# A change to a kernel

A Trainium2 kernel in Tile. Each change is traced through the code before it is run; then its result is given, and at the end why.

## The inputs

From the reference program:

~~~python
kernel_name = 'mk_seq_postln_d1_jaxref_r8_3449e5'
~~~

The reference program's inputs, by name, type and shape:

~~~text
L0_attn_x: float32 [2, 1024, 256]
L0_attn_Wq: float32 [256, 256]
L0_attn_Wk: float32 [256, 64]
L0_attn_Wv: float32 [256, 64]
L0_attn_Wo: float32 [256, 256]
L0_ffn_router_w: float32 [8, 256]
L0_ffn_gate_up_proj: float32 [8, 256, 1024]
L0_ffn_down_proj: float32 [8, 512, 256]
L0_ffn_shared_gate_w: float32 [256, 512]
L0_ffn_shared_up_w: float32 [256, 512]
L0_ffn_shared_down_w: float32 [512, 256]
~~~

## The kernel

This version passes the check below. Parts that the changes do not touch are left out, as marked.

~~~python
from contextlib import ExitStack
import concourse.bass as bass
import concourse.tile as tile
from concourse import mybir
from concourse.bass import ts
from concourse.masks import make_identity
from concourse._compat import with_exitstack
F32 = mybir.dt.float32
I32 = mybir.dt.int32
AF = mybir.ActivationFunctionType
ALU = mybir.AluOpType
AX = mybir.AxisListType
PSUM = bass.MemoryType.PSUM
P = 128
N_HEAD = 16
N_KV = 4
REP = N_HEAD // N_KV
HD = 16
PAD = 32
ROW_POS = 0
ROW_MAX = 1
ROW_HEAD = 16
EPS = 1e-5
MASKED = -3.0e38
LEAD = 10
MANUAL = {
# ... lines 27 to 32 left out
def alibi_slopes():
    start = 2.0 ** (-(2.0 ** (-(4 - 3))))
    return [start * start**i for i in range(N_KV)]
# ... lines 36 to 51 left out
):
    nc = tc.nc
    B, T, C = x.shape
    E, _, F2 = gate_up.shape
    FF = F2 // 2
    KC = C // P
    FC = FF // P
    QT = T // P
    NTT = B * QT
    TB = 512
    TPB = TB // P
    HALF = N_KV // 2
    OWN = 2
    NO = NTT - OWN
    QU = 4
    QP = P // QU
    SLOTS = E * OWN * P
    MORE = NO * P
    ROW = C + 4
    NUM, WT = C, C + 1
    GROUPS = [(0, QT), (QT + TPB, TPB), (QT, TPB)]
# ... lines 73 to 75 left out
    const = ctx.enter_context(tc.tile_pool(name="const", bufs=1))
    stat = ctx.enter_context(tc.tile_pool(name="stat", bufs=4))
    attn_scope = ExitStack()
    acon = attn_scope.enter_context(tc.tile_pool(name="acon", bufs=1))
    xs = const.tile([P, NTT, ROW], F32, tag="xs", name="xs")
    wq_raw = acon.tile([P, KC, C], F32, tag="wq_raw", name="wq_raw")
    wk_raw = acon.tile([P, KC, N_KV * HD], F32, tag="wk_raw", name="wk_raw")
    wv_sb = acon.tile([P, KC, N_KV * HD], F32, tag="wv", name="wv_sb")
    wo_sb = acon.tile([P, KC, C], F32, tag="wo", name="wo_sb")
    rw_raw = acon.tile([E, C], F32, tag="rw_raw", name="rw_raw")
# ... lines 86 to 93 left out
    sh_gu = const.tile([P, KC, F2], F32, tag="sh_gu", name="sh_gu")
    sh_d = const.tile([P, FC, C], F32, tag="sh_d", name="sh_d")
    mnegs = []
    for i in range(2):
        m = acon.tile([P, REP, N_KV, PAD], F32, tag=f"mneg{i}", name=f"mneg{i}")
        nc.gpsimd.memset(m, 0.0)
        mnegs.append(m)
    ident = const.tile([P, P], F32, tag="ident", name="ident")
    make_identity(nc, ident)
    neg_half = const.tile([P, 1], F32, tag="neg_half", name="neg_half")
    nc.gpsimd.memset(neg_half, -0.5)
    wq_r = acon.tile([P, KC, REP, N_KV, HD], F32, tag="wq_r", name="wq_r")
    wk_pad = acon.tile([P, KC, N_KV, PAD], F32, tag="wk_pad", name="wk_pad")
# ... lines 107 to 117 left out
    rowsel = acon.tile([P, 2], F32, tag="rowsel", name="rowsel")
    qbias = acon.tile([P, 1], F32, tag="qbias", name="qbias")
    slopes = acon.tile([P, N_KV], F32, tag="slopes", name="slopes")
# ... lines 121 to 127 left out
    kaug = acon.tile([P, T], F32, tag="kaug", name="kaug")
# ... lines 129 to 132 left out
    causal = acon.tile([P, P], F32, tag="causal", name="causal")
# ... lines 134 to 144 left out
    for b in range(B):
        v = acon.tile([P, QT, N_KV, PAD], F32, tag=f"v{b}", name=f"v_{b}")
# ... lines 147 to 149 left out
    iota_e = const.tile([P, E], F32, tag="iota_e", name="iota_e")
# ... lines 151 to 153 left out
    ones = const.tile([P, P], F32, tag="ones", name="ones")
    nc.gpsimd.memset(ones, 1.0)
    before = const.tile([P, P], F32, tag="before", name="before")
# ... lines 157 to 165 left out
    hot = const.tile([P, NTT, E], F32, tag="hot", name="hot")
    top = const.tile([P, NTT], F32, tag="top", name="top")
    first_e = const.tile([P, NTT], F32, tag="first_e", name="first_e")
    rank_f = const.tile([P, NTT], F32, tag="rank_f", name="rank_f")
    slots = const.tile([P, NTT], I32, tag="slots", name="slots")
    slots2 = const.tile([P, NTT], I32, tag="slots2", name="slots2")
    cum = const.tile([P, NTT + 1, E], F32, tag="cum", name="cum")
    nc.gpsimd.memset(cum[:, 0], 0.0)
    more_e = const.tile([P, NO * QU], I32, tag="more_e", name="more_e")
    how_many = const.tile([P, 1], I32, tag="how_many", name="how_many")
    x1T = const.tile([P, KC, NTT * P], F32, tag="x1T", name="x1T")
    rwT = acon.tile([P, KC, E], F32, tag="rwT", name="rwT")
    logits = const.tile([P, NTT, E], F32, tag="logits", name="logits")
# ... lines 179 to 182 left out
    more_xt = more_x.rearrange("(n p) c -> p n c", p=P)
# ... lines 184 to 187 left out
    def layernorm(t):
        st = stat.tile([P, nc.vector.BN_STATS_DIM], F32, tag="bn", name="bn")
        mv = stat.tile([P, nc.vector.BN_AGGR_DIM], F32, tag="mv", name="mv")
        rstd = stat.tile([P, 1], F32, tag="rstd", name="rstd")
        nc.vector.bn_stats(st, t)
        nc.vector.bn_aggr(mv, st)
        nc.vector.tensor_scalar_add(rstd, mv[:, 1:2], EPS)
        nc.gpsimd.tensor_tensor(rstd, rstd, neg_half, ALU.pow)
        return lambda: nc.vector.tensor_scalar(
            t, t, mv[:, 0:1], rstd, ALU.subtract, ALU.mult
        )
    def scatter(to, rows, index, last, group):
        inst = nc.gpsimd.indirect_dma_start(
            out=to,
            out_offset=bass.IndirectOffsetOnAxis(ap=index, axis=0),
            in_=rows,
            in_offset=None,
            bounds_check=last,
            oob_is_err=False,
        )
        tc.declare_no_dep(inst.ins, group=group, reason="rows differ")
        tc.add_to_no_dep_group(group, inst.ins)
    def scatter_x(tt):
        scatter(slot_x, xs[:, tt, :], slots[:, tt : tt + 1], SLOTS - 1, "x")
    def scatter_more(tt):
        scatter(more_x, xs[:, tt, :], slots2[:, tt : tt + 1], MORE - 1, "more")
    with (
        tc.tile_pool(name="xT", bufs=1) as xTp,
        tc.tile_pool(name="qk", bufs=2) as qkp,
        tc.tile_pool(name="probT", bufs=4) as ptp,
        tc.tile_pool(name="rowmax", bufs=2) as mp,
        tc.tile_pool(name="y", bufs=2) as yp,
        tc.tile_pool(name="rt", bufs=1) as rtp,
        tc.tile_pool(name="sh", bufs=1) as shp,
        tc.tile_pool(name="ps_st", bufs=6, space=PSUM) as ps_st,
        tc.tile_pool(name="ps_y", bufs=1, space=PSUM) as ps_y,
        tc.tile_pool(name="ps_m", bufs=1, space=PSUM) as ps_m,
        tc.manual_schedule(engines=MANUAL),
    ):
        qT, kT, xT = {}, {}, {}
        def pj_tile(name):
            return ps_m.tile([P, 512], F32, tag="m", name=name)
        def own_tiles(b, xTb):
            xT[b] = xTb
            kT[b] = qkp.tile([P, T], F32, tag="kT", name=f"kT_{b}")
            qT[b] = qkp.tile([P, REP, T], F32, tag="qT", name=f"qT_{b}")
        def other_rows(b, i, copy):
            copy(qT[b][:, :, i : i + 512], qbias.unsqueeze(2).broadcast_to([P, REP, 512]))
        def project(dst, b, w, cols):
            for c in range(KC):
                nc.tensor.matmul(
                    dst, lhsT=w(c), rhs=xT[b][:, c, cols], start=(c == 0), stop=(c == KC - 1)
                )
        def wq_of(m):
            return lambda c: wq_r[:, c, 2 * m : 2 * m + 2].rearrange("p r g d -> p (r g d)")
        def wk_of(c):
            return wk_pad[:, c].rearrange("p g d -> p (g d)")
        def bank(name):
            return ps_st.tile([P, 512], F32, tag="st", name=name)
        def turn_x(b, i):
            if b not in xT:
                xTb = ptp.tile([P, KC, T], F32, tag="pT", name=f"xT_{b}")
                own_tiles(b, xTb)
                for j in range(0, T, 512):
                    other_rows(b, j, nc.gpsimd.tensor_copy)
            for c in range(KC):
                tp = bank("xtp")
                for j in range(4):
                    nc.tensor.transpose(tp[:, ts(j, P)], xs[:, b * QT + i + j, ts(c, P)], ident)
                nc.scalar.copy(xT[b][:, c, i * P : (i + 4) * P], tp)
# ... lines 258 to 273 left out
        def do_q(b, i):
            cols = slice(i * P, (i + 4) * P)
            stage = ptp.tile([P, N_KV, 512], F32, tag="pT", name="q_all")[:, :2]
# ... lines 277 to 292 left out
        def projections():
            pieces = []
            for h, after in zip(halves, [*halves[1:], None]):
                if h != halves[0]:
                    pieces.append((14, lambda h=h: do_kv(*h)))
                if after:
                    pieces.append((4, lambda h=after: turn_x(*h)))
                pieces.append((14, lambda h=h: do_q(*h)))
            return pieces
        def first_projections():
            own_tiles(0, xTp.tile([P, KC, T], F32, tag="xT", name="xT_0"))
# ... lines 304 to 308 left out
            for c in range(KC):
                tp = bank("xtp0")
                for j in range(4):
                    nc.tensor.transpose(tp[:, ts(j, P)], xs[:, j, ts(c, P)], ident)
                nc.scalar.copy(xT[0][:, c, cols], tp)
            other_rows(0, 0, nc.scalar.copy)
            other_rows(0, 512, nc.gpsimd.tensor_copy)
# ... lines 316 to 319 left out
        def s_units(b, qt):
            units, done = [], 0
            while done <= qt:
                n = 4 if qt + 1 - done >= 4 else 2 if qt + 1 - done >= 2 else 1
                units = [(r, 4 // n, done, n) for r in range(0, REP, 4 // n)] + units
                done += n
            return [(b, qt, *u) for u in units]
        rowmax, parts = {}, {}
        def start_s(unit, h, j):
            b, qt, r0, nr, key, n = unit
            if (b, qt) not in rowmax:
# ... lines 331 to 333 left out
                rowmax[b, qt] = (
                    mp.tile([P, N_KV, REP, P], F32, tag="diag", name="diag"),
                    mp.tile([P, N_KV, REP, 4], F32, tag="past", name="past", bufs=6),
                )
                parts[b, qt] = {qt: 0}
            if key != qt:
                parts[b, qt].setdefault(key, len(parts[b, qt]))
            g = h * HALF + j
            rows = slice(g * PAD, (g + 1) * PAD)
            sp = bank("s_ps")
            return sp, [
                lambda r=r: nc.tensor.matmul(
                    sp[:, r * n * P : (r + 1) * n * P],
                    lhsT=qT[b][rows, r0 + r, ts(qt, P)],
                    rhs=kT[b][rows, key * P : (key + n) * P],
                    start=True,
                    stop=True,
                )
                for r in range(nr)
            ]
        def end_s(unit, h, sp, last):
            b, qt, r0, nr, key, n = unit
            diag, past = rowmax[b, qt]
# ... lines 357 to 371 left out
            for j in range(HALF):
                to, block = diag[:, h * HALF + j, heads], sp[j][:, :, past_n * P :]
                if j == 0:
                    bound = causal.unsqueeze(1).broadcast_to([P, nr, P])
                    nc.vector.tensor_tensor(to, block, bound, ALU.min)
                else:
                    nc.scalar.copy(to, block)
            if r0 + nr < REP or not last:
                return
            nc.gpsimd.affine_select(
# ... lines 382 to 389 left out
            for g in range(N_KV):
                chores.append(
                    (
                        slot + (1 if slot < 0 else 2),
                        (b, qt),
                        lambda g=g: nc.vector.tensor_reduce(
                            past[:, g, :, 0], diag[:, g], AX.X, ALU.max, negate=True
                        ),
# ... lines 398 to 400 left out
        def join_maxima(b, qt):
            for c in [c for c in chores if c[1] == (b, qt)]:
                chores.remove(c)
                c[2]()
            past = rowmax.pop((b, qt))[1]
            nc.vector.tensor_reduce(
                mnegs[qt % 2][:, :, :, ROW_MAX].rearrange("p r g -> p g r"),
                past[:, :, :, : len(parts[b, qt])],
                AX.X,
                ALU.min,
            )
        def spread_maxima(b, qt):
            mT = ps_m.tile([P, REP, P], F32, tag="m", name="mT")
            for r in range(REP):
                nc.tensor.transpose(
                    mT[:, r, :], mnegs[qt % 2][:, r].rearrange("p g d -> p (g d)"), ident
                )
            q = mp.tile([P, REP, P], F32, tag="qS", name="qS")
            nc.vector.tensor_add(q, qT[b][:, :, ts(qt, P)], mT)
            qS[b, qt] = q
            with_chore.add(slot)
        probs, yTs = {}, {}
        def start_t(b, qt, kt, h, j):
            g = h * HALF + j
            rows = slice(g * PAD, (g + 1) * PAD)
            tp = bank("t_ps")
            return tp, [
                lambda: nc.tensor.matmul(
                    tp,
                    lhsT=kT[b][rows, ts(kt, P)],
                    rhs=qS[b, qt][rows].rearrange("p r q -> p (r q)"),
                    start=True,
                    stop=True,
                )
            ]
        def end_t(b, qt, kt, h, tp):
            if (b, qt, kt) not in probs:
                if kt == qt:
                    p = ptp.tile([P, N_KV, 512], F32, tag="pD", name="pD", bufs=2)
                else:
                    p = ptp.tile([P, N_KV, 512], F32, tag="pT", name="pT")
# ... lines 442 to 457 left out
            )
            at(
                slot + (3 + h if qt >= 3 else 1),
                lambda: nc.scalar.activation(p, p, AF.Exp),
            )
        def product(b, qt, kt, start, stop, part=None):
            cols = slice(0, 512) if part is None else ts(part, 256)
            p = probs[b, qt, kt] if part == 0 else probs.pop((b, qt, kt))
            if start and part != 1:
                yTs[b, qt] = ps_y.tile([P, 512], F32, tag="y", name="yT")
            for g in range(N_KV):
                nc.tensor.matmul(
                    yTs[b, qt][g * PAD : (g + 1) * PAD, cols],
                    lhsT=vs[b][:, kt, g, :],
                    rhs=p[:, g, cols],
                    start=start and part != 1,
                    stop=stop and part != 0,
                )
            if stop and part != 0:
                posts.append([slot + (2 if s_queue and slot % 2 else 1), finish(b, qt)])
                posts[-1].append(next(posts[-1][1]))
        def small_tile(shape, name):
            if bursts_left:
                return ps_m.tile(shape, F32, tag="m", name=name)
            return ps_st.tile(shape, F32, tag="st", name=name)
        def finish(b, qt):
            tt = b * QT + qt
            y_raw = yp.tile([P, REP, P], F32, tag="y_raw", name="y_raw")
            y_n = yp.tile([P, N_KV, REP, HD], F32, tag="y_n", name="y_n")
            y_nT = yp.tile([P, KC, P], F32, tag="y_nT", name="y_nT")
# ... lines 488 to 493 left out
            rs = stat.tile([P, REP, N_KV], F32, tag="rs", name="rs")
# ... lines 495 to 499 left out
            )
            yield 1, 2 if s_queue else 1
            tp = small_tile([P, KC, P], "ytp")
            for c in range(KC):
# ... lines 504 to 514 left out
            with_chore.add(slot)
            norm = [lambda: norm.append(layernorm(xs[:, tt, :C]))]
            def go_on():
                if norm:
                    norm.pop()()
            if s_queue:
                with_chore.add(slot + 1)
                at(slot + 1, go_on)
                at(slot + 3, go_on)
                yield 1, 4
            else:
                go_on()
                go_on()
# ... lines 528 to 545 left out
        def route(k, spread):
            t0, n = GROUPS[k]
            k0 = sum(g[1] for g in GROUPS[:k])
            full = [P, n, E]
            ts_ = slice(t0, t0 + n)
# ... lines 551 to 564 left out
            for t in range(n):
                if spread and t % 2 == 0:
                    yield 0, 1
                nc.vector.tensor_add(cum[:, k0 + t + 1], cum[:, k0 + t], hot[:, t0 + t])
# ... lines 569 to 575 left out
            nc.tensor.matmul(
                rank2, lhsT=before, rhs=hot_.rearrange("p t e -> p (t e)"), start=True, stop=False
            )
            nc.tensor.matmul(
                rank2,
                lhsT=ones,
                rhs=cum[:, k0 : k0 + n].rearrange("p t e -> p (t e)"),
                start=False,
                stop=True,
            )
            place_f = rtp.tile([P, QT, E], F32, tag="place_f", name="place_f")[:, :n]
            slot_f = rtp.tile([P, QT], F32, tag="slot_f", name="slot_f")[:, :n]
            past_f = rtp.tile([P, QT], F32, tag="past_f", name="past_f")[:, :n]
# ... lines 589 to 592 left out
            nc.vector.tensor_scalar(
                past_f, rank_, float(OWN * P), float(SLOTS), ALU.is_ge, ALU.mult
            )
            nc.vector.tensor_scalar(first_, first_, float(E), float(OWN * P), ALU.add, ALU.mult)
            nc.vector.tensor_add(slot_f, rank_, first_)
            nc.vector.tensor_add(slot_f, slot_f, past_f)
# ... lines 599 to 603 left out
        def shared_pieces(tb):
            h = []
            def gate_and_up(f):
                if not h:
                    while chores:
                        chores.pop(0)[2]()
                    h.append(mp.tile([P, FC, TB], F32, tag="diag", name="h_sh"))
                gu = [bank("gu_sh") for k in range(2)]
                for k in range(2):
                    for c in range(KC):
                        col = k * FF + f * P
                        nc.tensor.matmul(
                            gu[k],
                            lhsT=sh_gu[:, c, col : col + P],
                            rhs=x1T[:, c, ts(tb, TB)],
                            start=(c == 0),
                            stop=(c == KC - 1),
                        )
                th = shp.tile([P, TB], F32, tag="th", name="th")
                nc.scalar.activation(th, gu[0], AF.Tanh, scale=0.5)
                nc.vector.scalar_tensor_tensor(
                    h[0][:, f], th, 1.0, gu[0], ALU.add, ALU.mult
                )
                nc.vector.scalar_tensor_tensor(
                    h[0][:, f], h[0][:, f], 0.5, gu[1], ALU.mult, ALU.mult
                )
            def down(i):
                dp = bank("dp_sh").rearrange("p (j c) -> p j c", c=C)
                for j in range(2):
                    for f in range(FC):
                        nc.tensor.matmul(
                            dp[:, j],
                            lhsT=h[0][:, f, ts(i + j, P)],
                            rhs=sh_d[:, f, :],
# ... lines 638 to 640 left out
                for j in range(2):
                    tt = tb * TPB + i + j
                    z = shp.tile([P, C], F32, tag="z", name="z_sh", bufs=2)
                    nc.vector.tensor_add(z, xs[:, tt, :C], dp[:, j])
                    nc.sync.dma_start(out=z_dram[ts(tt, P), :], in_=z)
            return [lambda f=f: gate_and_up(f) for f in range(FC)] + [
                lambda i=i: down(i) for i in range(0, TPB, 2)
            ]
        order = [(0, qt) for qt in range(QT)] + [(1, qt) for qt in reversed(range(QT))]
        steps, first = [], {}
        for b, qt in order:
            first[b, qt] = len(steps)
            steps += [(b, qt, kt) for kt in [qt, *range(qt)]]
        s_queue = [u for b, qt in order for u in s_units(b, qt)]
        slot = 0
        deferred, posts, products = [], [], []
        half = False
        chores, with_chore = [], set()
        seen, routed = set(), 0
        bursts_left = True
        tail = [p for tb in (0, 1, 3) for p in shared_pieces(tb)]
        def at(when, what):
            deferred.append((when, what))
        def run(*bursts):
            bursts = [list(m) for m in bursts]
            while any(bursts):
                for m in bursts:
                    for mm in m[:1]:
                        mm()
                    del m[:1]
        def after_burst():
            for d in [d for d in deferred if d[0] <= slot]:
                deferred.remove(d)
                d[1]()
        def advance(p):
            p[2] = next(p[1], None)
            if p[2] is None:
                posts.remove(p)
            else:
                p[0] = slot + p[2][1]
        def pieces(room, many=False):
            while True:
                for p in posts:
                    if p[0] <= slot and p[2][0] <= room:
                        if p[2][0] and not many:
                            room = 0
                        advance(p)
                        break
                else:
                    return
        def maxima():
            n = 0
            for k in order:
                if slot == 2 * first[k] - 4:
                    join_maxima(*k)
                if slot == 2 * first[k] - 3:
                    spread_maxima(*k)
                    n += 1
            return n
        def start_route(spread):
            nonlocal routed
            if routed < len(GROUPS):
                t0, k = GROUPS[routed]
                if seen.issuperset(range(t0, t0 + k)):
                    posts.append([slot + 1, route(routed, spread)])
                    posts[-1].append(next(posts[-1][1]))
                    routed += 1
        def chore():
            if slot not in with_chore and chores and chores[0][0] <= slot:
                chores.pop(0)[2]()
        def next_product():
            nonlocal half
            if not products or products[0][0] > slot:
                return False
            args = products[0][1]
            free = not (
                any(p[0] <= slot + 1 and p[2][0] for p in posts)
                or any(slot + 1 == 2 * n - 3 for n in first.values())
                or (len(products) > 1 and products[1][0] <= slot + 1)
            )
            if half:
                product(*products.pop(0)[1], part=1)
                half = False
                return False
            if free and (slot % 2 or not args[4]) and len(s_queue) > 1:
                product(*args, part=0)
                half = True
            else:
                product(*products.pop(0)[1])
            return True
        def gap(room):
            nonlocal slot
            after_burst()
            start_route(True)
            full = next_product()
            if maxima() or (full and len(posts) < 2):
                room = 0
            pieces(room)
            chore()
            slot += 1
        def wide_gap():
            nonlocal slot
            after_burst()
            start_route(False)
            if products and products[0][0] <= slot + 1:
                product(*products.pop(0)[1])
            if not maxima():
# ... lines 748 to 757 left out
        def last_gap():
            nonlocal slot
            slot += 1
            after_burst()
            start_route(False)
            while products:
                product(*products.pop(0)[1])
            pieces(4, many=True)
            if tail:
                tail.pop(0)()
            slot += 1
        first_projections()
        rps = ps_m.tile([P, KC, E], F32, tag="m", name="rps")
# ... lines 771 to 773 left out
        fill = projections()
        total = left = sum(p[0] for p in fill)
        slot = -LEAD
        for k in range(LEAD):
# ... lines 778 to 780 left out
            for h in range(2):
                end_s(unit, h, [sp for sp, _ in sps[h]], h == 1)
            while fill and left * LEAD > total * (LEAD - 1 - k):
                left -= fill[0][0]
                fill.pop(0)[1]()
            gap(0)
        nc.sync.dma_start(out=sh_gu[:, :, :FF], in_=sh_gate.rearrange("(c p) f -> p c f", p=P))
        nc.sync.dma_start(out=sh_gu[:, :, FF:], in_=sh_up.rearrange("(c p) f -> p c f", p=P))
        nc.sync.dma_start(out=sh_d, in_=sh_down.rearrange("(c p) n -> p c n", p=P))
        empty = shp.tile([P, ROW], F32, tag="th", name="empty")
        nc.gpsimd.memset(empty, 0.0)
        nc.gpsimd.memset(empty[:, NUM : NUM + 1].bitcast(I32), NTT * P)
        for to in (slot_xt, more_xt):
            n = to.shape[1]
            nc.sync.dma_start(out=to, in_=empty.unsqueeze(1).broadcast_to([P, n, ROW]))
        for n, (b, qt, kt) in enumerate(steps):
            last = n + 1 == len(steps) or steps[n + 1][:2] != (b, qt)
            made = []
            if kt != qt:
                made.append((2 * n + 2, (b, qt, kt, kt == 0, False)))
            if last:
                ready = max(2 * n + 2, 2 * first[b, qt] + (7 if qt >= 3 else 4))
                made.append((ready, (b, qt, qt, qt == 0, True)))
            if s_queue:
                unit = s_queue.pop(0)
                for h in range(2):
                    t, s = [], []
                    for j in range(HALF):
                        t.append(start_t(b, qt, kt, h, j))
                        s.append(start_s(unit, 1 - h, j))
                    run(t[0][1], s[0][1], t[1][1], s[1][1])
                    end_t(b, qt, kt, h, [tp for tp, _ in t])
# ... lines 813 to 815 left out
                    gap(6)
            else:
                t = [[start_t(b, qt, kt, h, j) for j in range(HALF)] for h in range(2)]
                run(*[m for hs in t for _, m in hs])
# ... lines 820 to 822 left out
                wide_gap()
        bursts_left = False
        while products or posts or routed < len(GROUPS):
            last_gap()
        after_burst()
# ... lines 828 to 830 left out
    with (
        tc.tile_pool(name="wgu", bufs=1) as wgup,
        tc.tile_pool(name="zt", bufs=1) as zp,
        tc.tile_pool(name="h", bufs=2) as hp,
        tc.tile_pool(name="act", bufs=2) as actp,
        tc.tile_pool(name="slot", bufs=4) as slp,
        tc.tile_pool(name="ps_gu", bufs=2, space=PSUM) as ps_gu,
        tc.tile_pool(name="ps_d", bufs=2, space=PSUM) as ps_d,
        tc.tile_pool(name="ps_t", bufs=2, space=PSUM) as ps_t,
        tc.tile_pool(name="rt2", bufs=1) as rtp,
        tc.manual_schedule(engines=MANUAL),
    ):
        def load(e, tag="", bufs=4, place=None):
            if place is None:
                gu = wgup.tile([P, KC, F2], F32, tag=f"wgu{tag}", name="wgu", bufs=bufs)
                d = wgup.tile([P, FC, C], F32, tag=f"wd{tag}", name="wd", bufs=bufs)
            else:
                gu, d = place
            if isinstance(e, int):
                e = slice(e, e + 1)
            nc.sync.dma_start(out=gu, in_=gate_up[e].rearrange("e (c p) f -> p (e c) f", p=P))
            nc.sync.dma_start(out=d, in_=down[e].rearrange("e (c p) n -> p (e c) n", p=P))
            return gu, d
        zts = []
        for i in range(4):
            z = zp.tile([P, OWN, C], F32, tag=f"zt{i}", name=f"zt{i}")
            nc.gpsimd.memset(z, 0.0)
            zts.append(z)
        def place_more():
            upto = rtp.tile([P, E, E], F32, tag="upto", name="upto")
# ... lines 861 to 870 left out
            def iota(n, step, base, name):
                t = rtp.tile([P, n], F32, tag=name, name=name)
                nc.gpsimd.iota(
                    t,
                    [[step, n]],
                    base=base,
                    channel_multiplier=0,
                    allow_small_or_imprecise_dtypes=True,
                )
                return t
            NQ = NO * QU
            starts = iota(NQ, QP, OWN * P, "starts")
            number = iota(NQ, 1, 0, "number")
            own = iota(E, OWN * P, 0, "own")
            count = ps_t.tile([P, E], F32, tag="t", name="count")
            nc.tensor.matmul(count, lhsT=ones, rhs=cum[:, NTT], start=True, stop=True)
            n_e = rtp.tile([P, E], F32, tag="n_e", name="n_e")
            many = rtp.tile([P, E, NQ], F32, tag="many", name="many")
            ends = rtp.tile([P, E], F32, tag="ends", name="ends")
            begin = rtp.tile([P, E], F32, tag="begin", name="begin")
            pairs = rtp.tile([P, E, E], F32, tag="pairs", name="pairs")
            further = rtp.tile([P, E], F32, tag="further", name="further")
            jump = rtp.tile([P, NTT], F32, tag="jump", name="jump")
            past_f = rtp.tile([P, NTT], F32, tag="past_f", name="past_f")
            place_f = rtp.tile([P, NTT, E], F32, tag="place_a", name="place_a")
            nc.vector.tensor_copy(n_e, count)
            shape = [P, E, NQ]
            nc.vector.tensor_tensor(
                many,
                n_e.unsqueeze(2).broadcast_to(shape),
                starts.unsqueeze(1).broadcast_to(shape),
                ALU.is_gt,
            )
            nc.vector.tensor_reduce(begin, many, AX.X, ALU.add)
            nc.vector.tensor_mul(pairs, upto, begin.unsqueeze(1).broadcast_to([P, E, E]))
            nc.vector.tensor_reduce(ends, pairs, AX.X, ALU.add)
            nc.vector.tensor_sub(begin, ends, begin)
            nc.vector.tensor_scalar(
                further, begin, float(QP), float(-OWN * P), ALU.mult, ALU.add
            )
            nc.vector.tensor_sub(further, further, own)
# ... lines 912 to 916 left out
            nc.vector.tensor_add(jump, jump, first_e)
            nc.vector.tensor_scalar(past_f, rank_f, float(OWN * P), None, ALU.is_lt)
            nc.vector.tensor_scalar_mul(past_f, past_f, float(2 * (SLOTS + MORE)))
            nc.vector.tensor_add(jump, jump, past_f)
            nc.vector.tensor_copy(slots2, jump)
            past_e = rtp.tile([P, NQ, E], F32, tag="many", name="past_e")
            tile_f = rtp.tile([P, NQ], F32, tag="tile_f", name="tile_f")
# ... lines 924 to 932 left out
            nc.vector.tensor_copy(more_e, tile_f)
            nc.vector.tensor_copy(how_many, ends[:, E - 1 : E])
        def shared(tb):
            xin = x1T[:, :, ts(tb, TB)]
            h = hp.tile([P, FC, TB], F32, tag="h", name="h")
            for f in range(FC):
                gp = ps_gu.tile([P, TB], F32, tag="g", name="gp")
                up = ps_gu.tile([P, TB], F32, tag="u", name="up")
                for dst, off in ((gp, 0), (up, FF)):
                    for c in range(KC):
                        nc.tensor.matmul(
                            dst,
                            lhsT=sh_gu[:, c, off + f * P : off + (f + 1) * P],
                            rhs=xin[:, c, :],
                            start=(c == 0),
                            stop=(c == KC - 1),
                        )
                sg = actp.tile([P, TB], F32, tag="sg", name="sg")
                nc.scalar.activation(sg, gp, AF.Silu)
                nc.vector.tensor_mul(h[:, f, :], sg, up)
            return h
        def shared_down(tb, h):
            for i in range(TPB):
                dp = ps_d.tile([P, C], F32, tag="d", name="dp")
                for f in range(FC):
                    nc.tensor.matmul(
                        dp,
                        lhsT=h[:, f, ts(i, P)],
                        rhs=sh_d[:, f, :],
                        start=(f == 0),
                        stop=(f == FC - 1),
                    )
                tt = tb * TPB + i
                z = actp.tile([P, C], F32, tag="z", name="z")
                nc.vector.tensor_add(z, xs[:, tt, :C], dp)
                nc.sync.dma_start(out=z_dram[ts(tt, P), :], in_=z)
        def fetch(w, queue=nc.scalar):
            row = slp.tile([P, many[w], ROW], F32, tag="row", name="row", bufs=6)
            x = slot_xt[:, w * OWN : (w + 1) * OWN] if w < E else more_xt[:, :1]
            queue = queue if w < E else nc.sync
            queue.dma_start(out=row, in_=x)
            return row
        def gather_z(z, row, n):
            for i in range(n):
                nc.gpsimd.indirect_dma_start(
                    out=z[:, i],
                    out_offset=None,
                    in_=z_dram,
                    in_offset=bass.IndirectOffsetOnAxis(
                        ap=row[:, i, NUM : NUM + 1].bitcast(I32), axis=0
                    ),
                    bounds_check=NTT * P - 1,
                    oob_is_err=False,
                )
            return z
        def weigh(row, n):
            for i in range(n):
                nc.vector.tensor_scalar_mul(
                    row[:, i, :C], row[:, i, :C], row[:, i, WT : WT + 1]
                )
        def turn(row, n):
            tp = ps_t.tile([P, KC, n, P], F32, tag="t", name="xtp")
            for i in range(n):
                for c in range(KC):
                    nc.tensor.transpose(tp[:, c, i, :], row[:, i, ts(c, P)], ident)
            xT = slp.tile([P, KC, n * P], F32, tag="xT", name="slot_xT", bufs=2)
            nc.scalar.copy(xT, tp.rearrange("p c n q -> p c (n q)"))
            return xT
        def norm_and_store(row, z, n, dps):
            last = []
            for i in range(n):
                dp = dps(i)
                nc.vector.tensor_add(z[:, i], z[:, i], dp)
                last.append(layernorm(z[:, i]))
            for i in range(n):
                last[i]()
                scatter(
                    out.flatten_outer_dims(),
                    z[:, i],
                    row[:, i, NUM : NUM + 1].bitcast(I32),
                    NTT * P - 1,
                    "out",
                )
        def gate_and_up(xT, e, between=None):
            h = hp.tile([P, FC, OWN * P], F32, tag="h", name="slot_h")
            for f in range(0, FC, 2):
                gp = ps_gu.tile([P, 2, OWN * P], F32, tag="g", name="gp")
                up = ps_gu.tile([P, 2, OWN * P], F32, tag="u", name="up")
                for dst, off in ((gp, 0), (up, FF)):
                    for j in range(2):
                        for c in range(KC):
                            col = off + (f + j) * P
                            nc.tensor.matmul(
                                dst[:, j],
                                lhsT=ws[e][0][:, c, col : col + P],
                                rhs=xT[:, c, :],
                                start=(c == 0),
                                stop=(c == KC - 1),
                            )
                sg = actp.tile([P, 2, OWN * P], F32, tag="sg", name="sg")
                nc.scalar.activation(sg, gp, AF.Silu)
                nc.vector.tensor_mul(h[:, f : f + 2], sg, up)
                if f == 0 and between:
                    between()
            return h
        def down_and_norm(row, z, h, e):
            def dps(i):
                dp = ps_d.tile([P, C], F32, tag="d", name="dp")
                for f in range(FC):
                    nc.tensor.matmul(
                        dp,
                        lhsT=h[:, f, ts(i, P)],
                        rhs=ws[e][1][:, f, :],
                        start=(f == 0),
                        stop=(f == FC - 1),
                    )
                return dp
            norm_and_store(row, z, OWN, dps)
        def gate_and_up_more(xT, ws):
            gp = ps_gu.tile([P, FF], F32, tag="g", name="gp")
            up = ps_gu.tile([P, FF], F32, tag="u", name="up")
            for dst, off in ((gp, 0), (up, FF)):
                for c in range(KC):
                    for k, (gu_q, _) in enumerate(ws):
                        nc.tensor.matmul(
                            dst[ts(k, QP)],
                            lhsT=xT[:, c, ts(k, QP)],
                            rhs=gu_q[:, c, off : off + FF],
                            start=(c == 0),
                            stop=(c == KC - 1),
                        )
            sg = actp.tile([P, FF], F32, tag="sg", name="sg")
            nc.scalar.activation(sg, gp, AF.Silu)
            h = slp.tile([P, FF], F32, tag="more_h", name="more_h", bufs=2)
            nc.vector.tensor_mul(h, sg, up)
            return h
        def turn_h(h):
            tp = ps_t.tile([P, FC, P], F32, tag="t", name="htp")
            for f in range(FC):
                nc.tensor.transpose(tp[:, f, :], h[:, ts(f, P)], ident)
            hT = slp.tile([P, FC, P], F32, tag="hT", name="slot_hT", bufs=2)
            nc.scalar.copy(hT, tp)
            return hT
        def down_and_norm_more(row, z, hT, ws):
            def dps(i):
                dp = ps_d.tile([P, C], F32, tag="d", name="dp")
                for f in range(FC):
                    for k, (_, d_q) in enumerate(ws):
                        nc.tensor.matmul(
                            dp[ts(k, QP)],
                            lhsT=hT[:, f, ts(k, QP)],
                            rhs=d_q[:, f, :],
                            start=(f == 0),
                            stop=(f == FC - 1),
                        )
                return dp
            norm_and_store(row, z, 1, dps)
        def weights_of(j, k):
            e = nc.values_load(
                more_e[0:1, j * QU + k : j * QU + k + 1],
                engines=(mybir.EngineType.SP,),
                min_val=0,
                max_val=E - 1,
                skip_runtime_bounds_check_because="a count of at most E, bounded by E - 1",
            )
            return load(bass.ds(e, 1), f"{k}", 1)
        ws = {e: load(e) for e in range(3)}
        h = shared(2)
        works = [*range(E - 1), E, E - 1]
        many = {w: OWN if w < E else 1 for w in works}
        rows = {e: fetch(e, nc.sync) for e in range(2)}
        ws[3] = load(3)
        for i in range(2):
            d = sh_gu[:, i].rearrange("p (f c) -> p f c", f=FC)
            ws[4 + i] = load(4 + i, place=(x1T[:, :, ts(i, F2)], d))
        shared_down(2, h)
        zs, xTs, hTs, quarters = {}, {}, {}, []
        again = list(range(NTT))
        def begin(w):
            zs[w] = gather_z(zts[w % 4], rows[w], many[w])
        def down_of(w):
            if w < E:
                down_and_norm(rows[w], zs[w], hTs[w], w)
            else:
                down_and_norm_more(rows[w], zs[w], hTs[w], quarters)
        weigh(rows[0], OWN)
        begin(0)
        xTs[0] = turn(rows[0], OWN)
        for i, w in enumerate(works):
            if i + 2 < len(works):
                v = works[i + 2]
                rows[v] = fetch(v)
            if i + 1 < len(works):
                weigh(rows[works[i + 1]], many[works[i + 1]])
            if w < E:
                between = (lambda: down_of(E)) if w == works[-1] else None
                hTs[w] = gate_and_up(xTs[w], w, between)
            else:
                h = gate_and_up_more(xTs[w], quarters)
            if i < 2:
                ws[6 + i] = load(6 + i)
            if 0 < i <= QU:
                quarters.append(weights_of(0, i - 1))
            if i + 1 < len(works):
                xTs[works[i + 1]] = turn(rows[works[i + 1]], many[works[i + 1]])
            if i > 0 and works[i - 1] != E:
                down_of(works[i - 1])
            if w == E:
                hTs[w] = turn_h(h)
            if i + 1 < len(works):
                begin(works[i + 1])
            if i == 0:
                place_more()
            k = 4 if i == 0 else 3
            for tt in again[:k]:
                scatter_more(tt)
            del again[:k]
        n = nc.values_load(
            how_many[0:1, 0:1],
            min_val=0,
            max_val=NO * QU,
            skip_runtime_bounds_check_because="a sum of quarters, at most NO * QU by their definition",
        )
        with tc.If(n > QU):
            for j in range(1, NO):
                quarters = [weights_of(j, k) for k in range(QU)]
                row = slp.tile([P, 1, ROW], F32, tag="more_row", name="row", bufs=1)
                nc.sync.dma_start(out=row, in_=more_xt[:, j : j + 1])
                weigh(row, 1)
                z = gather_z(zts[1 + j % 2], row, 1)
                h = gate_and_up_more(turn(row, 1), quarters)
                down_and_norm_more(row, z, turn_h(h), quarters)
        down_of(E - 1)
_INS = [
    "L0_attn_x",
    "L0_attn_Wq",
    "L0_attn_Wk",
    "L0_attn_Wv",
    "L0_attn_Wo",
    "L0_ffn_router_w",
    "L0_ffn_gate_up_proj",
# ... lines 1174 to 1178 left out
_OUTS = [((2, 1024, 256), "float32")]
def kernel(**inputs):
# ... lines 1181 to 1184 left out
    from concourse.bass_utils import run_bass_kernel_spmd as _run
    nc = _bacc.Bacc("TRN2", target_bir_lowering=False, num_devices=1)
    arrays, args = {}, []
    for name in _INS:
        a = _np.ascontiguousarray(inputs[name])
        arrays[f"in_{name}_dram"] = a
        args.append(
            nc.dram_tensor(
# ... lines 1193 to 1195 left out
    for i, (shape, dtype) in enumerate(_OUTS):
        dt = _mybir.dt.from_np(_np.dtype(dtype))
        args.append(nc.dram_tensor(f"out_{i}_dram", shape, dt, kind="ExternalOutput").ap())
    with _tile.TileContext(nc) as tc:
        attn_moe_postln_kernel(tc, *args)
    r = _run(nc, [arrays], core_ids=[0])
    got = tuple(r.results[0][f"out_{i}_dram"] for i in range(len(_OUTS)))
    return got[0]
~~~

## The check

Each version is built for the chip and then run in the instruction-level simulator with its race detector on. The run must end, and the outputs must be finite and agree with the reference within bounds. A version can fail by a data race, a semaphore race, a deadlock, NaN or inf, wrong values, a read of memory that it has not written, or a refusal by the build. The simulator fills memory that was never written with NaN and refuses most reads of bytes that still belong to an earlier tile. Tile gives a tile its slot at its first write; tiles of one tag take their slots in the order in which the code first writes them, while other ready work may be reordered; a deadlock over slots is found when the kernel is built.

## Change 1, to the kernel above

~~~diff
--- before.py
+++ after.py
@@ -951,8 +951,10 @@
                 nc.scalar.activation(sg, gp, AF.Silu)
                 nc.vector.tensor_mul(h[:, f, :], sg, up)
             return h
-        def shared_down(tb, h):
+        def shared_down(tb, h, between):
             for i in range(TPB):
+                if i == TPB // 2:
+                    between()
                 dp = ps_d.tile([P, C], F32, tag="d", name="dp")
                 for f in range(FC):
                     nc.tensor.matmul(
@@ -967,7 +969,7 @@
                 nc.vector.tensor_add(z, xs[:, tt, :C], dp)
                 nc.sync.dma_start(out=z_dram[ts(tt, P), :], in_=z)
         def fetch(w, queue=nc.scalar):
-            row = slp.tile([P, many[w], ROW], F32, tag="row", name="row", bufs=6)
+            row = slp.tile([P, OWN if w < E else 1, ROW], F32, tag="row", name="row", bufs=6)
             x = slot_xt[:, w * OWN : (w + 1) * OWN] if w < E else more_xt[:, :1]
             queue = queue if w < E else nc.sync
             queue.dma_start(out=row, in_=x)
@@ -990,21 +992,17 @@
                 nc.vector.tensor_scalar_mul(
                     row[:, i, :C], row[:, i, :C], row[:, i, WT : WT + 1]
                 )
-        def turn(row, n):
+        def turn(row, n, tag="xT", bufs=2):
             tp = ps_t.tile([P, KC, n, P], F32, tag="t", name="xtp")
             for i in range(n):
                 for c in range(KC):
                     nc.tensor.transpose(tp[:, c, i, :], row[:, i, ts(c, P)], ident)
-            xT = slp.tile([P, KC, n * P], F32, tag="xT", name="slot_xT", bufs=2)
+            xT = slp.tile([P, KC, n * P], F32, tag=tag, name="slot_xT", bufs=bufs)
             nc.scalar.copy(xT, tp.rearrange("p c n q -> p c (n q)"))
             return xT
-        def norm_and_store(row, z, n, dps):
+        def norm_and_store(row, z, n, dps, at_once=False):
             last = []
-            for i in range(n):
-                dp = dps(i)
-                nc.vector.tensor_add(z[:, i], z[:, i], dp)
-                last.append(layernorm(z[:, i]))
-            for i in range(n):
+            def store(i):
                 last[i]()
                 scatter(
                     out.flatten_outer_dims(),
@@ -1013,6 +1011,14 @@
                     NTT * P - 1,
                     "out",
                 )
+            for i in range(n):
+                dp = dps(i)
+                nc.vector.tensor_add(z[:, i], z[:, i], dp)
+                if i and at_once:
+                    store(i - 1)
+                last.append(layernorm(z[:, i]))
+            for i in range(n - 1 if at_once else 0, n):
+                store(i)
         def gate_and_up(xT, e, between=None):
             h = hp.tile([P, FC, OWN * P], F32, tag="h", name="slot_h")
             for f in range(0, FC, 2):
@@ -1047,7 +1053,7 @@
                         stop=(f == FC - 1),
                     )
                 return dp
-            norm_and_store(row, z, OWN, dps)
+            norm_and_store(row, z, OWN, dps, e == E - 1)
         def gate_and_up_more(xT, ws):
             gp = ps_gu.tile([P, FF], F32, tag="g", name="gp")
             up = ps_gu.tile([P, FF], F32, tag="u", name="up")
@@ -1098,15 +1104,20 @@
             return load(bass.ds(e, 1), f"{k}", 1)
         ws = {e: load(e) for e in range(3)}
         h = shared(2)
+        rows = {e: fetch(e, nc.sync) for e in range(2)}
+        ws[3] = load(3)
         works = [*range(E - 1), E, E - 1]
         many = {w: OWN if w < E else 1 for w in works}
-        rows = {e: fetch(e, nc.sync) for e in range(2)}
-        ws[3] = load(3)
+        zs, xTs, hTs, quarters = {}, {}, {}, []
+        def prepare(w):
+            xTs[w] = turn(rows[w], many[w])
+        def first_rows():
+            weigh(rows[0], OWN)
+            prepare(0)
+        shared_down(2, h, first_rows)
         for i in range(2):
             d = sh_gu[:, i].rearrange("p (f c) -> p f c", f=FC)
             ws[4 + i] = load(4 + i, place=(x1T[:, :, ts(i, F2)], d))
-        shared_down(2, h)
-        zs, xTs, hTs, quarters = {}, {}, {}, []
         again = list(range(NTT))
         def begin(w):
             zs[w] = gather_z(zts[w % 4], rows[w], many[w])
@@ -1115,9 +1126,26 @@
                 down_and_norm(rows[w], zs[w], hTs[w], w)
             else:
                 down_and_norm_more(rows[w], zs[w], hTs[w], quarters)
-        weigh(rows[0], OWN)
+        def rest_of_tiles():
+            n = nc.values_load(
+                how_many[0:1, 0:1],
+                min_val=0,
+                max_val=NO * QU,
+                skip_runtime_bounds_check_because="a sum of quarters, at most NO * QU",
+            )
+            with tc.If(n > QU):
+                for j in range(1, NO):
+                    ws = [weights_of(j, k) for k in range(QU)]
+                    row = slp.tile([P, 1, ROW], F32, tag="more_row", name="row", bufs=1)
+                    nc.sync.dma_start(out=row, in_=more_xt[:, j : j + 1])
+                    weigh(row, 1)
+                    z = gather_z(zts[1 + j % 2], row, 1)
+                    h = gate_and_up_more(turn(row, 1, "more_xT", 1), ws)
+                    down_and_norm_more(row, z, turn_h(h), ws)
+        def end_of_tiles():
+            down_of(E)
+            rest_of_tiles()
         begin(0)
-        xTs[0] = turn(rows[0], OWN)
         for i, w in enumerate(works):
             if i + 2 < len(works):
                 v = works[i + 2]
@@ -1125,7 +1153,10 @@
             if i + 1 < len(works):
                 weigh(rows[works[i + 1]], many[works[i + 1]])
             if w < E:
-                between = (lambda: down_of(E)) if w == works[-1] else None
+                if w == works[-1]:
+                    between = end_of_tiles
+                else:
+                    between = lambda v=works[i + 1]: prepare(v)
                 hTs[w] = gate_and_up(xTs[w], w, between)
             else:
                 h = gate_and_up_more(xTs[w], quarters)
@@ -1133,8 +1164,8 @@
                 ws[6 + i] = load(6 + i)
             if 0 < i <= QU:
                 quarters.append(weights_of(0, i - 1))
-            if i + 1 < len(works):
-                xTs[works[i + 1]] = turn(rows[works[i + 1]], many[works[i + 1]])
+            if w == E:
+                prepare(works[i + 1])
             if i > 0 and works[i - 1] != E:
                 down_of(works[i - 1])
             if w == E:
@@ -1147,21 +1178,6 @@
             for tt in again[:k]:
                 scatter_more(tt)
             del again[:k]
-        n = nc.values_load(
-            how_many[0:1, 0:1],
-            min_val=0,
-            max_val=NO * QU,
-            skip_runtime_bounds_check_because="a sum of quarters, at most NO * QU by their definition",
-        )
-        with tc.If(n > QU):
-            for j in range(1, NO):
-                quarters = [weights_of(j, k) for k in range(QU)]
-                row = slp.tile([P, 1, ROW], F32, tag="more_row", name="row", bufs=1)
-                nc.sync.dma_start(out=row, in_=more_xt[:, j : j + 1])
-                weigh(row, 1)
-                z = gather_z(zts[1 + j % 2], row, 1)
-                h = gate_and_up_more(turn(row, 1), quarters)
-                down_and_norm_more(row, z, turn_h(h), quarters)
         down_of(E - 1)
 _INS = [
     "L0_attn_x",
~~~

### Trace

1. The hunks in order.
 - `shared_down(tb, h, between)`: calls `between()` at `i == TPB // 2`, between two `ps_d` tiles.
 - `fetch`: shape `OWN if w < E else 1` instead of `many[w]`; tag `row`, 6 buffers.
 - `turn`: parameters `tag="xT", bufs=2`; PSUM tag `t` unchanged.
 - `norm_and_store`: inner `store(i)` and `at_once`; touches `stat` tiles, `z`, scatter group `out`.
 - `down_and_norm`: passes `e == E - 1`.
 - Setup: `rows`, `ws[3]` before `works`; `prepare`, `first_rows`; loads 4 and 5 now behind `shared_down`.
 - `rest_of_tiles`, `end_of_tiles`: the `If` becomes a function using `more_xT` with 1 buffer.
 - Loop: `between` is `prepare(v)` or `end_of_tiles`; `prepare` after `gate_and_up_more` when `w == E`; the block after the loop is removed.

2. Constants. `x1T[:, :, ts(i, F2)]` and `gp [P, FF]` in one bank fit C=256, KC=2, FF=512, F2=1024, FC=4. The output shape gives B=2, T=1024, so NTT=16 and NO=14. Loads 0 to 7 give E=8. `works` is 0,1,2,3,4,5,6,8,7.

3. Names at setup. Does `fetch` run before `many` exists? It does, but `many` is no longer read in it. `first_rows` reads `rows`, `many`, `xTs`, all assigned before `shared_down(2, h, first_rows)`. `begin` is defined before `begin(0)`. `rest_of_tiles` assigns `ws`, `h`, `row`, `z`, `n`, which makes them local there; `gate_and_up` still reads the outer `ws[e][0]`, and the two `_more` functions take theirs as a parameter. Names close.

4. `first_rows` inside `shared_down`. At i=2 the queue of TensorE has finished emitting the groups of dp 0 and 1; `weigh(rows[0], 2)` goes on VectorE, then four transposes into one `t` bank, then the ScalarE copy into `xT`. Could VectorE stall in a cycle? It waits for the fetch of `rows[0]`, which sits on the sync queue before `ws[3]` and before every z store. That fetch waits for `slot_x` scatters of the earlier phase. None of these waits for dp 2 or 3. The z store of i=0 also sits before them, so z slot 0 comes free for i=2. No cycle.

5. Loads 4 and 5 overwrite `x1T` columns 0 to 2047 and `sh_gu`. Readers, `shared(2)` and the first-phase tail among them, are all written earlier in the code, so Tile orders the overwrite after them. `sh_d`, still read by `shared_down`, is not a destination. `begin(0)` gathers `z_dram` after all four stores in program order. Moving the loads behind the stores removes no producer.

6. Tag `xT`, two slots. First writes: xT0 in `shared_down`, xT1 in the middle of `gate_and_up(0)`. At w=1, xT2 wants xT0's slot, whose last reader is `gate_and_up(0)` at f=2, already earlier on TensorE. Middle trip, w=4: xT5 wants xT3's slot, last read in `gate_and_up(3)`. At w=6, xT8 (1024 bytes of a 2048-byte slot) takes xT5's slot. At w=8, xT7 comes after `gate_and_up_more`, taking xT6's slot. Each needed release precedes its new writer.

7. Are the rows ready when turned early? At trip i, `weigh(rows[works[i + 1]], ...)` stands before `gate_and_up`, and that row was fetched at trip i-1, or at setup for row 1. For row 8: fetched at i=5, weighed and turned at i=6. The scatters into `more_x` take 4+3+3+3+3=16 tiles over i=0 to 4, so all precede that fetch. For row 7: fetched at i=6, weighed at i=7, turned at i=7. Weighing occurs once per row; `weigh(rows[0])` was moved, not repeated. Row slots: the ninth fetch, at i=6, needs the third row, scattered by `down_of(2)` at i=3. This closes.

8. PSUM. In `gate_and_up` the callback follows the last f=0 matmul and the `tensor_mul`, so no accumulation group is open in `g` or `u`. The `t` tile has a bank of its own. Banks: g 2, u 2, d 2, t 2, total 8; unchanged. The Trainium skill's PSUM page warns that a start flag clears bits over a whole bank and quadrant; here no partial sum remains open in a bank that the inserted work starts in.

9. `end_of_tiles` at i=8 (w=7). `down_of(8)` reads `rows[8]`, `zs[8]` in `zts[0]`, `hTs[8]` set by `turn_h` at i=7, and four `quarters` appended at i=1 to 4. `hTs[7]` is not set yet but `down_of(8)` does not index it. Good.

10. The `If` now stands between f=0 and f=2 of expert 7. Which live tiles can its 13 iterations need? Live: xT7, `slot_h` of 7, `ws[7]`, `rows[7]`, `zs[7]` in `zts[3]`. Would turning tiles in the body rotate onto xT7's slot, whose release comes after the `If`? The body says `turn(row, 1, "more_xT", 1)`, a separate slot whose previous readers are the same iteration's matmuls. `row` uses tag `more_row`; `more_h` and `hT` hold nothing needed later once `down_of(8)` ran; weight tags `wgu0` to `wgu3` are free after `down_of(8)`. `h` of tag `h` is not allocated there. z uses `zts[2]`, `zts[1]`, alternately, last used by w=6 and w=5, both finished. No slot cycle.

11. Tags `g`, `u`, `sg` are rotated inside the `If` and then again by f=2. Their tiles from f=0 are consumed by `tensor_mul` before the `If`, and those inside are consumed inside. Tag `d` is likewise used inside and then by the final `down_of(7)`. Reads of `how_many` and `more_e` follow `place_more` at i=0; some lines of it are left out, but its last write `nc.vector.tensor_copy(how_many, ...)` is printed.

12. `at_once` for e=7, n=2: i=0 makes dp 0, add, `layernorm` 0; i=1 makes dp 1, add, `store(0)`, `layernorm` 1; then `range(1, 2)` gives `store(1)`. Each store runs once, after its normalisation. For others `range(0, n)` keeps the old order. `stat` has 4 buffers per tag, only two live. Scatter rows differ, as the group declares; padded rows carry 2048, beyond `NTT * P - 1`.

13. Space. Growth is `more_xT`, 2 × 128 × 4 = 1024 bytes. Printed totals per partition: const about 49056, stat 640, weights 4 × 12288 + 4 × 12288 = 98304, zt 8192, h 16384, act 6144, slp 12480 + 4096 + 4096 + 4096 + 1056 = 25824, rt2 about 3776. Sum 208320, with the growth 209344. The Trainium skill puts usable SBUF at about 208 KiB, leaving about 3500. Left-out lines of `place_more` and the constants may add tiles; the printed lines show no overflow.

14. Operands: the moved operations keep their engines; GpSimd gets no PSUM operand, and `rstd` pow stays in SBUF.

15. Nothing found fails. The riskiest new access is the f=2 read of xT7 after the runtime branch, closed by the tag `more_xT`; second is the 1024-byte growth with unseen tiles. The forecast is a pass.

Verdict before the run: it passes the check (chance of passing: 77 in 100).

### Result

The version passed the check. It also gave the right result on a Trainium2 chip.

## Why change 1 passed

A near version deadlocked:

~~~text
DeadlockException: Deadlock detected!
Tile slot_xT_5041 (needed by I-5003, BassTileConditionalBlock from kernel.py::1136) is waiting for a slot of tag 'xT' of pool 'slot' (bufs=2); only 1 of that tag's slots is held (by slot_xT_4904), but this control-flow block can't start until as many are free as its body uses.
If the tiles on a line above must be live at the same time, raise bufs= for their tag or give some of them another tag.
  line 1215, in kernel: with _tile.TileContext(nc) as tc:
~~~

From that version to this one:

~~~diff
--- before.py
+++ after.py
@@ -993,10 +993,10 @@
                     row[:, i, :C], row[:, i, :C], row[:, i, WT : WT + 1]
                 )
-        def turn(row, n):
+        def turn(row, n, tag="xT", bufs=2):
             tp = ps_t.tile([P, KC, n, P], F32, tag="t", name="xtp")
             for i in range(n):
                 for c in range(KC):
                     nc.tensor.transpose(tp[:, c, i, :], row[:, i, ts(c, P)], ident)
-            xT = slp.tile([P, KC, n * P], F32, tag="xT", name="slot_xT", bufs=2)
+            xT = slp.tile([P, KC, n * P], F32, tag=tag, name="slot_xT", bufs=bufs)
             nc.scalar.copy(xT, tp.rearrange("p c n q -> p c (n q)"))
             return xT
@@ -1141,5 +1141,5 @@
                     weigh(row, 1)
                     z = gather_z(zts[1 + j % 2], row, 1)
-                    h = gate_and_up_more(turn(row, 1), ws)
+                    h = gate_and_up_more(turn(row, 1, "more_xT", 1), ws)
                     down_and_norm_more(row, z, turn_h(h), ws)
         def end_of_tiles():
~~~

The riskiest place is the moved `with tc.If(n > QU):`. `end_of_tiles` now runs as `between` in the last expert's `gate_and_up`, after f=0. At f=2, `rhs=xT[:, c, :]` still reads that expert's turned rows, so their `xT` slot cannot be released before the block ends.

The deciding rule comes from the message: a control-flow block "can't start until as many are free as its body uses". In the near version the body called `turn(row, 1)`, whose 13 unrolled trips use both slots of `xT` (`bufs=2`). One was held by `slot_xT_4904`, likely the last expert's tile. The block waited for that slot, and the slot's release waited for matmuls written after the block: a cycle.

The line that prevents it is `h = gate_and_up_more(turn(row, 1, "more_xT", 1), ws)`, with `tag=tag` and `bufs=bufs` in `turn`. The body then needs one slot of a tag that nothing outside it uses.

The kernel before change 1 had the plain `turn(row, 1)` in the block too. There the block stood after the loop, when every `gate_and_up` read was already written, so both `xT` slots could come free.

The trace in hindsight. The forecast was right. Step 10 decided it: it asked whether the body would rotate onto the last expert's `xT` slot and closed that with `more_xT`. One phrase there is false: "whose previous readers are the same iteration's matmuls"; with one buffer, each trip's slot was last read by the preceding trip's matmuls. Step 10 looked for rotation; the message states the wider condition, that the block can't start until as many of the tag's slots are free as its body uses. Step 11's tags `g`, `u`, `sg` and `d` satisfy that, since their earlier tiles are consumed before the block. Step 13's sum recounts to 208320 and 209344, but rested on left-out lines of `place_more` and the constants; the pass settles that the build found room.

To carry over. When a runtime conditional is moved between uses of a live tile, check for each tag whose tiles are first written in its body that as many slots as the body uses are free at its start, with no release that waits for code after it.
